# A change to a kernel

A Trainium2 kernel in raw Bass. Each change is traced through the code before it is run; then its result is given, and at the end why.

## The inputs

The reference program's inputs, by name, type and shape:

~~~text
L0_attn_x: float32 [4, 1024, 128]
L0_attn_Wqkv_w: float32 [384, 128]
L0_attn_Wqkv_b: float32 [384]
L0_attn_gn_w: float32 [128]
L0_attn_gn_b: float32 [128]
L0_attn_out_w: float32 [128, 128]
L0_attn_out_b: float32 [128]
L0_ffn_router_w: float32 [16, 128]
L0_ffn_bias: float32 [16]
L0_ffn_gate_w: float32 [16, 128, 128]
L0_ffn_up_w: float32 [16, 128, 128]
L0_ffn_down_w: float32 [16, 128, 128]
L0_ffn_sh_gate_w: float32 [128, 256]
L0_ffn_sh_up_w: float32 [128, 256]
L0_ffn_sh_down_w: float32 [256, 128]
~~~

## The kernel

This version passes the check below. Parts that the changes do not touch are left out, as marked.

~~~python
from contextlib import ExitStack
import concourse.bass as bass
from concourse import mybir
F32 = mybir.dt.float32
F32R = mybir.dt.float32r
ALU = mybir.AluOpType
ACT = mybir.ActivationFunctionType
AX = mybir.AxisListType
P = 128
HEAD = 4
EPS = 1e-5
GROUPS, PER_GROUP = 4, 4
TOP_GROUPS, TOP_K = 2, 4
ROUTED_SCALE = 2.5
SHARED = 2
BLOCK = 512
TILES = BLOCK // P
NEAR_ZERO = 2.0 ** -24
TAKEN = -2.0 ** 126
FIRSTS = (3.0e38, 2.5e38, 2.0e38, 1.5e38)
def macaron_kernel(nc, x, Wqkv_w, Wqkv_b, gn_w, gn_b, out_w, out_b, router_w, bias,
                   gate_w, up_w, down_w, sh_gate_w, sh_up_w, sh_down_w, out):
    BATCH, SEQ, D = x.shape
    E = router_w.shape[0]
    UNITS = SHARED + E
    PAIR = 2 * UNITS
    BT = SEQ // P
    NBLK = BATCH * SEQ // BLOCK
    STEPS = 2 * NBLK
    PAIRS = STEPS // 2
    LAST = PAIRS - 1
    ATT0, ATT1 = 2, BATCH + 2
    LAG = 4
    TS = 2
    SLOTS = 4
    ESEM = 4
    CSEM = 2
    AHEAD = 10
    ROUTE_OPS = 20
    CONSTS = 11
    IDENT_AT = 4
    ATT_OPS = 20
    assert D == P and BT * P == SEQ and NBLK == 2 * BATCH and E == GROUPS * PER_GROUP
    x_v = x.rearrange("b (p j) d -> b p j d", j=BT)
    out_v = out.rearrange("b (p h j) d -> b h p j d", h=2, j=TILES)
    ctx = ExitStack()
    with ctx:
        def sb(name, shape, dt=F32):
            return ctx.enter_context(nc.sbuf_tensor(name, shape, dt))
        def pb(name):
            return ctx.enter_context(nc.psum_tensor(name, [P, 512], F32))
        def sem(name):
            return ctx.enter_context(nc.semaphore(name))
        X = sb("X", [P, BATCH * BT, P])
        W_in = sb("W_in", [P, UNITS, 3, P])
        W_hi = sb("W_hi", [P, UNITS, 3, P], F32R)
        W_lo = sb("W_lo", [P, UNITS, 3, P], F32R)
        XT = sb("XT", [P, BLOCK])
        XT_hi = sb("XT_hi", [P, 2, BLOCK], F32R)
        XT_lo = sb("XT_lo", [P, 2, BLOCK], F32R)
        S = sb("S", [P, 2, BLOCK])
        T = sb("T", [P, TS, BLOCK])
        A = sb("A", [P, SLOTS, BLOCK])
        A_hi = sb("A_hi", [P, SLOTS, BLOCK], F32R)
        A_lo = sb("A_lo", [P, SLOTS, BLOCK], F32R)
        CB = sb("CB", [P, E, BLOCK])
        YT = sb("YT", [P, BLOCK])
        bst = sb("bst", [P, TILES, 6])
        parts = sb("parts", [P, 5, TILES])
        nmean = sb("nmean", [P, TILES])
        vareps = sb("vareps", [P, TILES])
        rstd = sb("rstd", [P, TILES])
        shift = sb("shift", [P, TILES])
        XN = sb("XN", [P, TILES, P])
        lg = sb("lg", [P, TILES, E])
        near = sb("near", [P, TILES, E])
        sil = sb("sil", [P, TILES, E])
        rcl = sb("rcl", [P, TILES, E])
        score = sb("score", [P, TILES, E])
        sel = sb("sel", [P, TILES, E])
        hi2 = sb("hi2", [P, TILES * GROUPS, 2])
        pairs3 = sb("pairs3", [P, TILES * GROUPS, 3])
        gsc = sb("gsc", [P, TILES, GROUPS])
# ... lines 84 to 95 left out
        CT = sb("CT", [E * TILES, P])
# ... lines 97 to 100 left out
        before = sb("before", [P, TILES, GROUPS, GROUPS])
# ... lines 102 to 104 left out
        RT = sb("RT", [P, E])
# ... lines 106 to 124 left out
        XA = sb("XA", [P, BT, P + 1])
        XAT = sb("XAT", [P, BT, P])
        GS = sb("GS", [P, P + 1])
# ... lines 128 to 135 left out
        AT = sb("AT", [P, P + 1])
# ... lines 137 to 159 left out
        combT = nc.dram_tensor("combT", [STEPS, E, BLOCK], F32, kind="Internal").ap()
# ... lines 161 to 175 left out
        logits_done, silu_route, route_seq = sem("logits_done"), sem("silu_route"), sem("route_seq")
# ... lines 177 to 188 left out
        def gate_left(step, w):
            if w < SHARED:
                return silu_done, UNITS * step + w + 1
            return gate_weighted, E * step + w - SHARED + 1
        @block.sync
        def _(sp):
# ... lines 195 to 211 left out
            for dst, src in ((Wq[:, 0:P], Wqkv_w[0:P]),
# ... lines 213 to 221 left out
                sp.dma_start(dst, src).then_inc(small_in, 16)
            def spread_weights(t, first):
                sp.wait_ge(ct_ready, t + 1)
                sp.dma_start(combT[bass.ds(t, 1)].rearrange("o e (j p) -> (o e j) p", p=P),
                             CT[:, :]).then_inc(ct_stored, 16)
                sp.wait_ge(ct_stored, 16 * (t + 1))
                for g in range(E // CSEM):
                    if not first:
                        sp.wait_ge(gate_weighted, E * (t - 1) + (g + 1) * CSEM)
                    src = combT[bass.ds(t, 1), g * CSEM:(g + 1) * CSEM, :]
                    sp.dma_start(CB[:, g * CSEM:(g + 1) * CSEM, :],
                                 src.broadcast_to([P, CSEM, BLOCK])).then_inc(cb_in[g], 16)
            def store(t):
                sp.wait_ge(x_updated, t + 1)
                blk = t - NBLK
                dst = out_v[bass.ds(blk // 2, 1), bass.ds(blk % 2, 1)]
                sp.dma_start(dst.rearrange("b h p j d -> (b h p) j d"),
                             X[:, bass.ds(blk * TILES, TILES), :]).then_inc(stored, 16)
# ... lines 240 to 248 left out
        def _(pool):
            def split_low(unit):
                pool.wait_ge(w_hi_done, unit + 1)
                pool.tensor_tensor(W_lo[:, unit, :, :], W_in[:, unit, :, :],
                                   W_hi[:, unit, :, :].bitcast(F32),
                                   ALU.subtract).then_inc(w_lo_done, 1)
            def split_activations(n, slot):
                pool.wait_ge(high_done, n + 1)
                pool.tensor_tensor(A_lo[:, slot, :], A[:, slot, :], A_hi[:, slot, :].bitcast(F32),
                                   ALU.subtract).then_inc(low_done, 1)
            def step_rstd(t):
                pool.wait_ge(stats_seq, 4 * (t + 1))
                pool.tensor_tensor(rstd[:, :], vareps[:, :], half[:, 0:TILES],
                                   ALU.pow).then_inc(rstd_ready, 1)
                pool.wait_ge(rstd_ready, 2 * t + 1)
                pool.tensor_tensor(shift[:, :], nmean[:, :], rstd[:, :], ALU.mult).then_inc(rstd_ready, 1)
            def next_low(t, q):
                pool.wait_ge(xt_hi_ready, t + 1)
                pool.tensor_tensor(XT_lo[:, q, :], XT[:, :], XT_hi[:, q, :].bitcast(F32),
                                   ALU.subtract).then_inc(xt_lo_ready, 1)
# ... lines 269 to 272 left out
            pool.affine_select(out=ident[:, :], in_=ident[:, :], compare_op=ALU.not_equal, fill=1.0,
                               base=0, pattern=[[-1, P]], channel_multiplier=1).then_inc(const_seq, 1)
            step_rstd(0)
            pool.memset(before[:, :, :, :], 1.0).then_inc(const_seq, 1)
# ... lines 277 to 280 left out
            pool.affine_select(out=before[:, :, :, :], in_=before[:, :, :, :], compare_op=ALU.is_ge,
                               fill=0.0, base=-1, pattern=[[0, TILES], [1, GROUPS], [-1, GROUPS]],
                               channel_multiplier=0).then_inc(const_seq, 1)
            heads = blk1[:, :].rearrange("p (h c) -> p h c", c=HEAD)
            pool.affine_select(out=heads, in_=heads, compare_op=ALU.is_ge, fill=0.0, base=0,
                               pattern=[[-HEAD, P // HEAD], [0, HEAD]],
                               channel_multiplier=1).then_inc(const_seq, 1)
            pool.wait_ge(const_seq, 10)
            pool.affine_select(out=heads, in_=heads, compare_op=ALU.is_ge, fill=0.0, base=HEAD - 1,
                               pattern=[[HEAD, P // HEAD], [0, HEAD]],
                               channel_multiplier=-1).then_inc(const_seq, 1)
            def pair(p, first, attention, last):
                n = PAIR * p
                for u in range(PAIR):
                    w, s = u % UNITS, u // UNITS
                    early = first and s == 0
                    if early and u < 3:
                        split_low(2 * SHARED + 2 * u)
                        split_low(2 * SHARED + 2 * u + 1)
                    if early and w == 1:
                        step_rstd(1)
                    if w == 13 and not last:
                        step_rstd(2 * p + s + 2)
                    if w == (7 if early else 1) and not (last and s == 1):
                        next_low(2 * p + s + 1, (s + 1) % 2)
                    if attention and u == 3:
                        pool.wait_ge(att_seq, ATT_OPS * (p - ATT0) + 4)
                        pool.tensor_tensor(arstd[:, :], avar[:, :], half[:, :],
                                           ALU.pow).then_inc(att_pow, 1)
                        pool.wait_ge(att_pow, 3 * (p - ATT0) + 1)
                        pool.tensor_tensor(ashift[:, :], anmean[:, :], arstd[:, :],
                                           ALU.mult).then_inc(att_pow, 1)
                    if attention and u == 27:
                        pool.wait_ge(att_seq, ATT_OPS * (p - ATT0) + 15)
                        pool.tensor_tensor(grstd[:, :], gvar[:, :], half[:, 0:1],
                                           ALU.pow).then_inc(att_pow, 1)
                    if not (first and u == 0):
                        split_activations(n + u - 1, (u - 1) % SLOTS)
            for unit in range(2 * SHARED):
                split_low(unit)
            pool.wait_ge(route_seq, ROUTE_OPS)
            pair(0, True, False, False)
            for p in range(1, ATT0):
# ... lines 324 to 331 left out
        def _(pe):
            def product(dst, hi_w, lo_w, hi_x, lo_x, start, stop):
                pe.matmul(dst, hi_w, hi_x, start=start, stop=False)
                pe.matmul(dst, lo_w, hi_x, start=False, stop=False)
                return pe.matmul(dst, hi_w, lo_x, start=False, stop=stop)
            def down(n, u, t):
                w = u % UNITS
                if w == 0 and not (isinstance(t, int) and t == 0):
                    pe.wait_ge(y_copied, t)
                pe.wait_ge(low_done, n + u + 1)
                product(yP[:, :], W_hi[:, w, 2, :], W_lo[:, w, 2, :], A_hi[:, u % SLOTS, :],
                        A_lo[:, u % SLOTS, :], w == 0, w == UNITS - 1).then_inc(down_done, 1)
            def transpose_back(t):
                pe.wait_ge(y_copied, t + 1)
                for j in range(TILES):
                    mm = pe.transpose(backP[:, j * P:(j + 1) * P], YT[:, j * P:(j + 1) * P], ident[:, :])
                mm.then_inc(y_back, 1)
            def transpose_next(t):
                pe.wait_ge(xn_ready, 2 * (t + 1))
                if not (isinstance(t, int) and t == 0):
                    pe.wait_ge(ct_ready, t)
                for j in range(TILES):
                    mm = pe.transpose(prepP[:, j * P:(j + 1) * P], XN[:, j, :], ident[:, :])
                mm.then_inc(xt_done, 1)
            def logits(t):
                pe.wait_ge(xt_ready, t + 1)
                for j in range(TILES):
                    mm = pe.matmul(prepP[:, j * E:(j + 1) * E], XT[:, j * P:(j + 1) * P], RT[:, :],
                                   start=True, stop=True)
                mm.then_inc(logits_done, 1)
            def transpose_weights(t):
                pe.wait_ge(route_seq, ROUTE_OPS * (t + 1))
                pe.transpose(prepP[:, 0:P], comb[:, :], ident[:, :]).then_inc(ct_done, 1)
            def attention_stage(u, b):
# ... lines 366 to 372 left out
                if u in (9, 12):
                    g = (u - 9) // 3
                    if g == 0:
                        pe.wait_ge(x_updated, 2 * (b + ATT0))
                    else:
                        pe.wait_ge(att_act, 6 * b + 2)
                    for j in range(TILES):
# ... lines 380 to 417 left out
                            mm = pe.matmul(bank[:, j * P:(j + 1) * P], XAT[:, g * TILES + j, :], Bm[:, :],
                                           start=True, stop=True)
                        mm.then_inc(att_pe, 1)
            def pair(p, first, attention, last, after=False):
                n, t0 = PAIR * p, 2 * p
                for u in range(PAIR + (LAG if last else 0)):
                    w, s = u % UNITS, u // UNITS
                    if u < PAIR:
                        if first and u < UNITS:
                            if u < AHEAD:
                                pe.wait_ge(w_lo_done, u + 1)
                            else:
                                pe.wait_ge(w_lo_late, u + 1 - AHEAD)
                        if w == 0:
                            pe.wait_ge(xt_lo_ready, t0 + s + 1)
                        left = gate_left(t0 + (u - 2) // UNITS, (u - 2) % UNITS)
                        for i, (dst, done, left) in enumerate(((gateP[u % 2], gate_done, left),
                                                               (upP[u % 2], up_done, (mul_done, n + u - 1)))):
                            if not (first and u < 2):
                                pe.wait_ge(*left)
                            product(dst[:, :], W_hi[:, w, i, :], W_lo[:, w, i, :], XT_hi[:, s, :],
                                    XT_lo[:, s, :], True, True).then_inc(done, 1)
                    if not (first and u < LAG):
                        down(n, u - LAG, t0 + (u - LAG) // UNITS)
                    if w == 6 and not (first and s == 0):
                        if attention and s == 1:
                            pe.wait_ge(att_act, 6 * (p - ATT0) + 3)
                        if s == 0 and after:
                            pe.wait_ge(attended, 2 * (p - ATT0 + 1))
                        transpose_back(t0 + s - 1)
                    if first and u == 1:
                        transpose_weights(0)
                    if first and u == 6:
                        pe.wait_ge(small_in, 16 * 10)
                        for i, matrix in enumerate((Wk_in, Wv_in, Wo_in)):
                            mm = pe.transpose(attP[:, i * P:(i + 1) * P], matrix[:, :], ident[:, :])
                        mm.then_inc(setup_psum, 1)
                    early = first and s == 0
                    if early and w == 5:
                        transpose_next(1)
                    if not (last and s >= 1):
                        if w == (7 if early else 1):
                            logits(t0 + s + 1)
                        if w == (16 if early else 11):
                            transpose_weights(t0 + s + 1)
                    if w == 17 and not last:
                        transpose_next(t0 + s + 2)
                    if attention:
                        attention_stage(u, p - ATT0)
            pe.wait_ge(const_seq, IDENT_AT)
            pe.wait_ge(router_in, 16)
            pe.transpose(attP[:, 3 * P:3 * P + E], R_in[:, :], ident[0:E, 0:E]).then_inc(setup_psum, 1)
            transpose_next(0)
            pe.wait_ge(setup_sb, 1)
            logits(0)
            pair(0, True, False, False)
            for p in range(1, ATT0):
                pair(p, False, False, False)
            with pe.Fori(ATT0, ATT1) as p:
                pair(p, False, True, False, True)
            for p in range(ATT1, LAST):
                pair(p, False, False, False, p == ATT1)
            pair(LAST, False, False, True)
            transpose_back(STEPS - 1)
        @block.scalar
        def _(act):
            def split_high(unit):
                if unit == 0:
                    act.wait_ge(w_in[0], 48)
                if unit >= SHARED and (unit - SHARED) % ESEM == 0:
                    act.wait_ge(w_in[1 + (unit - SHARED) // ESEM], 48)
                act.copy(W_hi[:, unit, :, :], W_in[:, unit, :, :]).then_inc(w_hi_done, 1)
            def copy_y(t):
                act.wait_ge(down_done, UNITS * (t + 1))
                act.copy(YT[:, :], yP[:, :]).then_inc(y_copied, 1)
            def normalise(t, blk, part):
                act.wait_ge(rstd_ready, 2 * (t + 1))
                for j in range(part * TILES // 2, (part + 1) * TILES // 2):
                    ins = act.activation(XN[:, j, :], X[:, bass.ds(blk * TILES + j, 1), :]
                                         .rearrange("p o d -> p (o d)"), ACT.Identity,
                                         scale=rstd[:, j:j + 1], bias=shift[:, j:j + 1])
                ins.then_inc(xn_ready, 1)
            def next_high(t, q):
                act.wait_ge(xt_ready, t + 1)
                act.copy(XT_hi[:, q, :], XT[:, :]).then_inc(xt_hi_ready, 1)
            def route_silu(t):
                act.wait_ge(route_seq, ROUTE_OPS * t + 2)
                act.activation(sil[:, :, :], lg[:, :, :], ACT.Silu).then_inc(silu_route, 1)
            def copy_weights(t):
                act.wait_ge(ct_done, t + 1)
                if not (isinstance(t, int) and t == 0):
                    act.wait_ge(ct_stored, 16 * t)
                act.copy(CT[:, :], prepP[0:E * TILES, 0:P]).then_inc(ct_ready, 1)
# ... lines 511 to 528 left out
                    act.wait_ge(att_pe, 12 * b + 6)
                    act.copy(AT[:, :], attP[:, 0:P + 1]).then_inc(att_act, 1)
                    act.copy(Am[:, :], attP[:, 2 * P:3 * P]).then_inc(att_act, 1)
                if u == 32:
                    act.wait_ge(att_pe, 12 * b + 10)
                    act.copy(Bm[:, :], attP[:, 0:P]).then_inc(att_act, 1)
            def pair(p, first, attention, last):
                n, t0 = PAIR * p, 2 * p
                for u in range(PAIR + (LAG + 1 if last else 0)):
                    w, s = u % UNITS, u // UNITS
                    if w == LAG and not (first and s == 0):
                        copy_y(t0 + s - 1)
                    if u < PAIR:
                        act.wait_ge(gate_done, n + u + 1)
                        if w < SHARED:
                            if not (first and u < 2):
                                act.wait_ge(mul_done, n + u - 1)
                            dst = S[:, u % 2, :]
                        else:
                            dst = gateP[u % 2][:, :]
                        act.activation(dst, gateP[u % 2][:, :], ACT.Silu).then_inc(silu_done, 1)
                    if first and u == 1:
                        copy_weights(0)
                    if first and u == 7:
                        act.wait_ge(setup_psum, 2)
                        for i, matrix in enumerate((WkT, WvT, WoT)):
                            act.copy(matrix[:, :], attP[:, i * P:(i + 1) * P]).then_inc(setup_sb, 1)
                    if first and u + AHEAD < UNITS:
                        split_high(u + AHEAD)
                    if u <= PAIR and not (first and u == 0):
                        v = u - 1
                        act.wait_ge(mul_done, n + v + 1)
                        if not (first and v < SLOTS):
                            act.wait_ge(down_done, n + v + 1 - SLOTS)
                        act.copy(A_hi[:, v % SLOTS, :], A[:, v % SLOTS, :]).then_inc(high_done, 1)
                    early = first and s == 0
                    if early and w in (2, 3):
                        normalise(1, 1, w - 2)
                    if not (last and s >= 1):
                        if w == (6 if early else 0):
                            next_high(t0 + s + 1, (s + 1) % 2)
                        if w == (9 if early else 3):
                            route_silu(t0 + s + 1)
                        if w == (17 if early else 12):
                            copy_weights(t0 + s + 1)
                    if w in (14, 16) and not last:
                        normalise(t0 + s + 2, 2 * ((p + 1) % BATCH) + s, w // 2 - 7)
                    if attention:
                        attention_stage(u, p - ATT0)
            act.wait_ge(const_seq, 2)
            act.activation(warm[:, :], half[:, 0:1], ACT.Silu)
            normalise(0, 0, 0)
            normalise(0, 0, 1)
            act.wait_ge(setup_psum, 1)
            act.copy(RT[:, :], attP[:, 3 * P:3 * P + E]).then_inc(setup_sb, 1)
            next_high(0, 0)
            for unit in range(SHARED):
                split_high(unit)
            route_silu(0)
            for unit in range(SHARED, AHEAD):
                split_high(unit)
            pair(0, True, False, False)
            for p in range(1, ATT0):
                pair(p, False, False, False)
            with act.Fori(ATT0, ATT1) as p:
                pair(p, False, True, False)
            for p in range(ATT1, LAST):
                pair(p, False, False, False)
            pair(LAST, False, False, True)
        @block.vector
        def _(dve):
            def merge_stats(seq, base, halves, nmean_out, var_out, tmp):
                dve.wait_ge(seq, base + 1)
                dve.tensor_tensor(tmp[:, 0, :], halves[:, :, 1], halves[:, :, 4], ALU.add)
                dve.tensor_tensor(tmp[:, 1, :], halves[:, :, 1], halves[:, :, 4], ALU.subtract)
                dve.tensor_tensor(tmp[:, 2, :], halves[:, :, 2], halves[:, :, 5], ALU.add).then_inc(seq, 1)
                dve.wait_ge(seq, base + 2)
                dve.tensor_scalar(nmean_out, tmp[:, 0, :], -0.5, None, ALU.mult)
                dve.scalar_tensor_tensor(tmp[:, 3, :], tmp[:, 1, :], 0.25, tmp[:, 1, :], ALU.mult, ALU.mult)
                dve.tensor_scalar(tmp[:, 4, :], tmp[:, 2, :], 1.0 / P, EPS, ALU.mult,
                                  ALU.add).then_inc(seq, 1)
                dve.wait_ge(seq, base + 3)
                dve.tensor_tensor(var_out, tmp[:, 3, :], tmp[:, 4, :], ALU.add).then_inc(seq, 1)
            def split_low(unit):
                dve.wait_ge(w_hi_done, unit + 1)
                dve.tensor_tensor(W_lo[:, unit, :, :], W_in[:, unit, :, :],
                                  W_hi[:, unit, :, :].bitcast(F32), ALU.subtract).then_inc(w_lo_late, 1)
            def stats(t, blk):
                for j in range(TILES):
                    ins = dve.bn_stats(bst[:, j, :], X[:, bass.ds(blk * TILES + j, 1), :]
                                       .rearrange("p o d -> p (o d)"))
                ins.then_inc(stats_seq, 1)
                merge_stats(stats_seq, 4 * t, bst, nmean[:, :], vareps[:, :], parts)
            def next_full(t):
                dve.wait_ge(xt_done, t + 1)
                if not (isinstance(t, int) and t == 0):
                    dve.wait_ge(xt_lo_ready, t)
                dve.tensor_copy(XT[:, :], prepP[:, :]).then_inc(xt_ready, 1)
            G16 = TILES * GROUPS
            comb_v = comb[:, 0:E * TILES].rearrange("p (e j) -> p j e", j=TILES)
            def route(t, part):
                base = ROUTE_OPS * t
                sel4 = sel[:, :, :].rearrange("p t (g i) -> p (t g) i", i=PER_GROUP)
                if part == 0:
                    dve.wait_ge(logits_done, t + 1)
                    flat = prepP[:, 0:TILES * E]
                    near_f = near[:, :, :].rearrange("p t e -> p (t e)")
                    dve.tensor_scalar(near_f, flat, 1.0, 1.0, ALU.add,
                                      ALU.is_equal).then_inc(route_seq, 1)
                    dve.wait_ge(route_seq, base + 1)
                    dve.scalar_tensor_tensor(lg[:, :, :].rearrange("p t e -> p (t e)"), near_f, NEAR_ZERO,
                                             flat, ALU.mult, ALU.add).then_inc(route_seq, 1)
                    dve.wait_ge(route_seq, base + 2)
                    dve.reciprocal(rcl[:, :, :], lg[:, :, :]).then_inc(route_seq, 1)
                if part == 1:
                    dve.wait_ge(silu_route, t + 1)
                    dve.wait_ge(route_seq, base + 3)
                    dve.tensor_tensor(score[:, :, :], sil[:, :, :], rcl[:, :, :],
                                      ALU.mult).then_inc(route_seq, 1)
                    dve.wait_ge(route_seq, base + 4)
                    dve.tensor_tensor(sel[:, :, :], score[:, :, :],
                                      ebias[:, :].unsqueeze(1).broadcast_to([P, TILES, E]), ALU.add).then_inc(route_seq, 1)
                if part == 2:
                    dve.wait_ge(route_seq, base + 5)
                    dve.tensor_tensor(hi2[:, :, :], sel4[:, :, 0:2], sel4[:, :, 2:4],
                                      ALU.max).then_inc(route_seq, 1)
                    dve.tensor_tensor(pairs3[:, :, 0:2], sel4[:, :, 0:2], sel4[:, :, 2:4],
                                      ALU.add).then_inc(route_seq, 1)
                    dve.wait_ge(route_seq, base + 6)
                    dve.tensor_tensor(pairs3[:, :, 2], hi2[:, :, 0], hi2[:, :, 1],
                                      ALU.add).then_inc(route_seq, 1)
                    dve.wait_ge(route_seq, base + 8)
                    dve.tensor_reduce(gsc[:, :, :].rearrange("p t g -> p (t g)"), pairs3[:, :, :],
                                      AX.X, ALU.max).then_inc(route_seq, 1)
                if part == 3:
                    dve.wait_ge(route_seq, base + 9)
                    other = gsc[:, :, :].unsqueeze(2).broadcast_to([P, TILES, GROUPS, GROUPS])
                    own = gsc[:, :, :].unsqueeze(3).broadcast_to([P, TILES, GROUPS, GROUPS])
                    dve.tensor_tensor(ahead[:, :, :, 0, :], other, own, ALU.is_gt).then_inc(route_seq, 1)
                    dve.tensor_tensor(eq[:, :, :, :], other, own, ALU.is_equal).then_inc(route_seq, 1)
                    dve.wait_ge(route_seq, base + 11)
                    dve.tensor_tensor(ahead[:, :, :, 1, :], eq[:, :, :, :], before[:, :, :, :],
                                      ALU.mult).then_inc(route_seq, 1)
                    dve.wait_ge(route_seq, base + 12)
                    dve.tensor_reduce(grank[:, :], ahead[:, :, :, :, :].rearrange("p t g a h -> p (t g) (a h)"),
                                      AX.X, ALU.add).then_inc(route_seq, 1)
                if part == 4:
                    dve.wait_ge(route_seq, base + 13)
                    dve.tensor_scalar(gmask[:, :], grank[:, :], float(TOP_GROUPS), None,
                                      ALU.is_lt).then_inc(route_seq, 1)
                    dve.wait_ge(route_seq, base + 14)
                    gm = gmask[:, :].unsqueeze(2).broadcast_to([P, G16, PER_GROUP])
                    pk = picked[:, :, :].rearrange("p t (g i) -> p (t g) i", i=PER_GROUP)
                    dve.tensor_tensor(pk, sel4, gm, ALU.mult).then_inc(route_seq, 1)
                    dve.wait_ge(route_seq, base + 15)
                    gm = gmask[:, :].rearrange("p (t g) -> p t g", g=GROUPS).unsqueeze(3)
                    gm = gm.broadcast_to([P, TILES, GROUPS, PER_GROUP])
                    pk = picked[:, :, :].rearrange("p t (g i) -> p t g i", i=PER_GROUP)
                    mk = masked[:, :, 8 - TOP_K:].rearrange("p t (g i) -> p t g i", i=PER_GROUP)
                    dve.scalar_tensor_tensor(mk, gm, -1.0, pk, ALU.add, ALU.add).then_inc(route_seq, 1)
                if part == 5:
                    for j in range(TILES):
                        ins = dve.max(top8[:, j, :], masked[:, j, :])
                    ins.then_inc(route_seq, 1)
                if part == 6:
                    for j in range(TILES):
                        ins = dve.match_replace(left8[:, j, :], top8[:, j, :], masked[:, j, :], TAKEN)
                    ins.then_inc(route_seq, 1)
                if part == 7:
                    dve.wait_ge(route_seq, base + 18)
                    dve.scalar_tensor_tensor(wsel[:, :, :], left8[:, :, 8 - TOP_K:], TAKEN, score[:, :, :],
                                             ALU.is_equal, ALU.mult).then_inc(route_seq, 1)
                    dve.wait_ge(route_seq, base + 19)
                    dve.tensor_reduce(wsum[:, :], wsel[:, :, :], AX.X, ALU.add).then_inc(norm_seq, 1)
                    dve.wait_ge(norm_seq, 3 * t + 1)
                    dve.tensor_scalar(wsum[:, :], wsum[:, :], 1e-20, None, ALU.add).then_inc(norm_seq, 1)
                    dve.wait_ge(norm_seq, 3 * t + 2)
                    dve.reciprocal(wrec[:, :], wsum[:, :]).then_inc(norm_seq, 1)
                    dve.wait_ge(norm_seq, 3 * t + 3)
                    rec = wrec[:, :].unsqueeze(2).broadcast_to([P, TILES, E])
                    dve.scalar_tensor_tensor(comb_v, wsel[:, :, :], ROUTED_SCALE, rec,
                                             ALU.mult, ALU.mult).then_inc(route_seq, 1)
            def residual(t, blk):
                dve.wait_ge(y_back, t + 1)
                xb = X[:, bass.ds(blk * TILES, TILES), :].rearrange("p j d -> p (j d)")
                dve.scalar_tensor_tensor(xb, backP[:, :], 0.5, xb, ALU.mult,
                                         ALU.add).then_inc(x_updated, 1)
            def attention_stage(u, b):
                v = ATT_OPS * b
                if u < 3:
                    if u == 0:
                        dve.wait_ge(x_updated, 2 * b + 2)
                    for j in range(3 * u, min(3 * u + 3, BT)):
                        ins = dve.bn_stats(ast[:, j, :], X[:, bass.ds(b * BT + j, 1), :]
                                           .rearrange("p o d -> p (o d)"))
                    if u == 2:
                        ins.then_inc(att_seq, 1)
                        merge_stats(att_seq, v, ast, anmean[:, :], avar[:, :], aparts)
                if u == 11:
                    dve.wait_ge(att_act, 6 * b + 1)
                    dve.tensor_scalar(s_row[:, :], ones[:, :], GS[:, P:P + 1], None,
                                      ALU.mult).then_inc(att_seq, 1)
                    dve.tensor_scalar(Gc[:, P:P + 1], GS[:, P:P + 1], 1.0 / SEQ, None, ALU.mult)
                    dve.tensor_scalar(nmu[:, :], GS[:, P:P + 1], -1.0 / SEQ / SEQ, None, ALU.mult)
                    dve.tensor_scalar(Gn[:, :], GS[:, 0:P], 1.0 / SEQ, None, ALU.mult).then_inc(att_seq, 1)
                if u == 14:
                    dve.wait_ge(att_pe, 12 * b + 4)
                    dve.wait_ge(att_seq, v + 6)
                    dve.scalar_tensor_tensor(P1[:, :], bvb[:, :], GS[:, P:P + 1], attP[:, 0:P],
                                             ALU.mult, ALU.add)
                    dve.scalar_tensor_tensor(rv[:, :], bvb[:, :], float(SEQ), attP[:, P:2 * P],
                                             ALU.mult, ALU.add).then_inc(att_seq, 1)
# ... lines 741 to 765 left out
                    dve.wait_ge(att_pe, 12 * b + 9)
                    dve.tensor_scalar(gvar[:, :], attP[:, 3 * P:3 * P + 1], EPS, None,
                                      ALU.add).then_inc(att_seq, 1)
                if u == 29:
                    dve.wait_ge(att_pow, 3 * b + 3)
                    dve.tensor_tensor(gsc1[:, :], grstd[:, :], gw[:, :], ALU.mult).then_inc(att_seq, 1)
                    dve.wait_ge(att_seq, v + 16)
                    dve.tensor_tensor(gms[:, :], gmean[:, :], gsc1[:, :], ALU.mult)
                    dve.tensor_scalar(ATs[:, :], AT[:, 0:P], gsc1[:, :], None, ALU.mult).then_inc(att_seq, 1)
                    dve.wait_ge(att_seq, v + 17)
                    dve.tensor_tensor(gsh[:, :], gb[:, :], gms[:, :], ALU.subtract).then_inc(att_seq, 1)
                    dve.wait_ge(att_seq, v + 18)
                    dve.scalar_tensor_tensor(z1[:, :], AT[:, P:P + 1], gsc1[:, :], gsh[:, :],
                                             ALU.mult, ALU.add).then_inc(z_ready, 1)
                    dve.wait_ge(z_ready, b + 1)
                    dve.tensor_scalar(zb[:, :], ones[:, :], z1[:, :], None, ALU.mult).then_inc(att_seq, 1)
                if u == 33:
                    dve.wait_ge(att_pe, 12 * b + 10)
                    dve.wait_ge(att_act, 6 * b + 6)
                    dve.tensor_tensor(brow[:, :], attP[:, P:2 * P], bob[:, :], ALU.add).then_inc(att_seq, 1)
                if u == 34:
                    dve.wait_ge(att_seq, v + 20)
                    for g in range(BT // TILES):
                        xb = X[:, bass.ds(b * BT + g * TILES, TILES), :]
                        dve.tensor_tensor(xb, xb, brow[:, :].unsqueeze(1).broadcast_to([P, TILES, P]),
                                          ALU.add).then_inc(row_added, 1)
                if u == 35:
                    for g, bank in enumerate((attP, backP)):
                        xb = X[:, bass.ds(b * BT + g * TILES, TILES), :].rearrange("p j d -> p (j d)")
                        dve.wait_ge(att_pe, 12 * b + 11 + g)
                        dve.wait_ge(row_added, 2 * b + 1 + g)
                        dve.tensor_tensor(xb, bank[:, :], xb, ALU.add).then_inc(attended, 1)
            def weight(t, u, w):
                e = w - SHARED
                if e % CSEM == 0:
                    dve.wait_ge(cb_in[e // CSEM], 16 * (t + 1))
                dve.tensor_tensor(T[:, u % TS, :], gateP[u % 2][:, :], CB[:, e, :],
                                  ALU.mult).then_inc(gate_weighted, 1)
            def pair(p, first, attention, last):
                n, t0 = PAIR * p, 2 * p
                for u in range(PAIR):
                    w, s = u % UNITS, u // UNITS
                    early = first and s == 0
                    if w in ((13, 14) if early else (7, 8)) and not (last and s == 1):
                        dve.wait_ge(route_seq, ROUTE_OPS * (t0 + s + 1) + (16 if w in (7, 13) else 17))
                    dve.wait_ge(silu_done, n + u + 1)
                    if w < SHARED:
                        gated = S[:, u % 2, :]
                    else:
                        weight(t0 + s, u, w)
                        gated = T[:, u % TS, :]
                        dve.wait_ge(gate_weighted, E * (t0 + s) + w - SHARED + 1)
                    dve.wait_ge(up_done, n + u + 1)
                    if not (first and u < SLOTS):
                        dve.wait_ge(low_done, n + u + 1 - SLOTS)
                    dve.tensor_tensor(A[:, u % SLOTS, :], upP[u % 2][:, :], gated,
                                      ALU.mult).then_inc(mul_done, 1)
                    if w == 7 and not (first and s == 0):
                        residual(t0 + s - 1, 2 * ((p - 1 + s) % BATCH) + (1 - s))
                    if early and w == 0:
                        dve.wait_ge(x_second, 16)
                        stats(1, 1)
                    if not (last and s == 1):
                        at = 6 if early else 0
                        if w == at:
                            next_full(t0 + s + 1)
                        if at + 2 <= w < at + 10:
                            route(t0 + s + 1, w - at - 2)
                    if w == 12 and not last:
                        if early:
                            dve.wait_ge(x_rest, 16 * (BATCH - 1))
                        dve.wait_ge(mul_done, n + u + 1)
                        stats(t0 + s + 2, 2 * ((p + 1) % BATCH) + s)
                    if first and u + AHEAD < UNITS:
                        split_low(u + AHEAD)
                    if first and u == PAIR - 1:
                        dve.tensor_scalar(blkm[:, :], blk1[:, :], 1.0 / HEAD, None,
                                          ALU.mult).then_inc(attended, 2)
                    if attention:
                        attention_stage(u, p - ATT0)
            dve.memset(comb[:, :], 0.0)
            for i, first_value in enumerate(FIRSTS):
                dve.memset(masked[:, :, i], first_value)
            dve.wait_ge(x_first, 16)
            stats(0, 0)
            next_full(0)
            dve.wait_ge(xt_hi_ready, 1)
            dve.tensor_tensor(XT_lo[:, 0, :], XT[:, :], XT_hi[:, 0, :].bitcast(F32),
                              ALU.subtract).then_inc(xt_lo_ready, 1)
            dve.wait_ge(ebias_in, 16)
            dve.wait_ge(const_seq, CONSTS)
            for part in range(8):
                if part in (5, 6):
                    dve.wait_ge(route_seq, 16 if part == 5 else 17)
                route(0, part)
            pair(0, True, False, False)
            for p in range(1, ATT0):
                pair(p, False, False, False)
            with dve.Fori(ATT0, ATT1) as p:
                pair(p, False, True, False)
            for p in range(ATT1, LAST):
                pair(p, False, False, False)
            pair(LAST, False, False, True)
            residual(STEPS - 1, NBLK - 1)
_INS = ["L0_attn_x", "L0_attn_Wqkv_w", "L0_attn_Wqkv_b", "L0_attn_gn_w", "L0_attn_gn_b",
        "L0_attn_out_w", "L0_attn_out_b", "L0_ffn_router_w", "L0_ffn_bias", "L0_ffn_gate_w",
        "L0_ffn_up_w", "L0_ffn_down_w", "L0_ffn_sh_gate_w", "L0_ffn_sh_up_w", "L0_ffn_sh_down_w"]
_OUTS = [((4, 1024, 128), "float32")]
def kernel(**inputs):
    import numpy as _np
    import concourse.bacc as _bacc
    from concourse import mybir as _mybir
    from concourse.bass_utils import run_bass_kernel_spmd as _run
    nc = _bacc.Bacc("TRN2", target_bir_lowering=False, num_devices=1)
    arrays, args = {}, []
    for name in _INS:
        a = _np.ascontiguousarray(inputs[name])
        arrays[f"in_{name}_dram"] = a
        args.append(nc.dram_tensor(f"in_{name}_dram", a.shape, _mybir.dt.from_np(a.dtype), kind="ExternalInput").ap())
    for i, (shape, dtype) in enumerate(_OUTS):
        dt = _mybir.dt.from_np(_np.dtype(dtype))
        args.append(nc.dram_tensor(f"out_{i}_dram", shape, dt, kind="ExternalOutput").ap())
    macaron_kernel(nc, *args)
    r = _run(nc, [arrays], core_ids=[0])
    got = tuple(r.results[0][f"out_{i}_dram"] for i in range(len(_OUTS)))
    return got[0]
~~~

## The check

Each version is built for the chip and then run in the instruction-level simulator with its race detector on. The run must end, and the outputs must be finite and agree with the reference within bounds. A version can fail by a data race, a semaphore race, a deadlock, NaN or inf, wrong values, a read of memory that it has not written, or a refusal by the build. The simulator fills memory that was never written with NaN and refuses most reads of bytes that still belong to an earlier tile.

## Change 1, to the kernel above

~~~diff
--- before.py
+++ after.py
@@ -37,6 +37,7 @@
     CSEM = 2
     AHEAD = 10
     ROUTE_OPS = 20
+    ROUTE_EARLY = {8: (0, 1), 9: (2,), 10: (3, 4), 11: (5,), 12: (6,), 13: (7,), 14: (8,), 15: (9,)}
     CONSTS = 11
     IDENT_AT = 4
     ATT_OPS = 20
@@ -458,7 +459,7 @@
                     if not (last and s >= 1):
                         if w == (7 if early else 1):
                             logits(t0 + s + 1)
-                        if w == (16 if early else 11):
+                        if w == (16 if early else 13):
                             transpose_weights(t0 + s + 1)
                     if w == 17 and not last:
                         transpose_next(t0 + s + 2)
@@ -569,7 +570,7 @@
                             next_high(t0 + s + 1, (s + 1) % 2)
                         if w == (9 if early else 3):
                             route_silu(t0 + s + 1)
-                        if w == (17 if early else 12):
+                        if w == (17 if early else 14):
                             copy_weights(t0 + s + 1)
                     if w in (14, 16) and not last:
                         normalise(t0 + s + 2, 2 * ((p + 1) % BATCH) + s, w // 2 - 7)
@@ -638,9 +639,10 @@
                     dve.wait_ge(route_seq, base + 1)
                     dve.scalar_tensor_tensor(lg[:, :, :].rearrange("p t e -> p (t e)"), near_f, NEAR_ZERO,
                                              flat, ALU.mult, ALU.add).then_inc(route_seq, 1)
+                if part == 1:
                     dve.wait_ge(route_seq, base + 2)
                     dve.reciprocal(rcl[:, :, :], lg[:, :, :]).then_inc(route_seq, 1)
-                if part == 1:
+                if part == 2:
                     dve.wait_ge(silu_route, t + 1)
                     dve.wait_ge(route_seq, base + 3)
                     dve.tensor_tensor(score[:, :, :], sil[:, :, :], rcl[:, :, :],
@@ -648,34 +650,35 @@
                     dve.wait_ge(route_seq, base + 4)
                     dve.tensor_tensor(sel[:, :, :], score[:, :, :],
                                       ebias[:, :].unsqueeze(1).broadcast_to([P, TILES, E]), ALU.add).then_inc(route_seq, 1)
-                if part == 2:
+                if part == 3:
                     dve.wait_ge(route_seq, base + 5)
                     dve.tensor_tensor(hi2[:, :, :], sel4[:, :, 0:2], sel4[:, :, 2:4],
                                       ALU.max).then_inc(route_seq, 1)
                     dve.tensor_tensor(pairs3[:, :, 0:2], sel4[:, :, 0:2], sel4[:, :, 2:4],
                                       ALU.add).then_inc(route_seq, 1)
-                    dve.wait_ge(route_seq, base + 6)
+                if part == 4:
+                    dve.wait_ge(route_seq, base + 7)
                     dve.tensor_tensor(pairs3[:, :, 2], hi2[:, :, 0], hi2[:, :, 1],
                                       ALU.add).then_inc(route_seq, 1)
                     dve.wait_ge(route_seq, base + 8)
                     dve.tensor_reduce(gsc[:, :, :].rearrange("p t g -> p (t g)"), pairs3[:, :, :],
                                       AX.X, ALU.max).then_inc(route_seq, 1)
-                if part == 3:
                     dve.wait_ge(route_seq, base + 9)
                     other = gsc[:, :, :].unsqueeze(2).broadcast_to([P, TILES, GROUPS, GROUPS])
                     own = gsc[:, :, :].unsqueeze(3).broadcast_to([P, TILES, GROUPS, GROUPS])
                     dve.tensor_tensor(ahead[:, :, :, 0, :], other, own, ALU.is_gt).then_inc(route_seq, 1)
                     dve.tensor_tensor(eq[:, :, :, :], other, own, ALU.is_equal).then_inc(route_seq, 1)
+                if part == 5:
                     dve.wait_ge(route_seq, base + 11)
                     dve.tensor_tensor(ahead[:, :, :, 1, :], eq[:, :, :, :], before[:, :, :, :],
                                       ALU.mult).then_inc(route_seq, 1)
                     dve.wait_ge(route_seq, base + 12)
                     dve.tensor_reduce(grank[:, :], ahead[:, :, :, :, :].rearrange("p t g a h -> p (t g) (a h)"),
                                       AX.X, ALU.add).then_inc(route_seq, 1)
-                if part == 4:
                     dve.wait_ge(route_seq, base + 13)
                     dve.tensor_scalar(gmask[:, :], grank[:, :], float(TOP_GROUPS), None,
                                       ALU.is_lt).then_inc(route_seq, 1)
+                if part == 6:
                     dve.wait_ge(route_seq, base + 14)
                     gm = gmask[:, :].unsqueeze(2).broadcast_to([P, G16, PER_GROUP])
                     pk = picked[:, :, :].rearrange("p t (g i) -> p (t g) i", i=PER_GROUP)
@@ -686,15 +689,15 @@
                     pk = picked[:, :, :].rearrange("p t (g i) -> p t g i", i=PER_GROUP)
                     mk = masked[:, :, 8 - TOP_K:].rearrange("p t (g i) -> p t g i", i=PER_GROUP)
                     dve.scalar_tensor_tensor(mk, gm, -1.0, pk, ALU.add, ALU.add).then_inc(route_seq, 1)
-                if part == 5:
+                if part == 7:
                     for j in range(TILES):
                         ins = dve.max(top8[:, j, :], masked[:, j, :])
                     ins.then_inc(route_seq, 1)
-                if part == 6:
+                if part == 8:
                     for j in range(TILES):
                         ins = dve.match_replace(left8[:, j, :], top8[:, j, :], masked[:, j, :], TAKEN)
                     ins.then_inc(route_seq, 1)
-                if part == 7:
+                if part == 9:
                     dve.wait_ge(route_seq, base + 18)
                     dve.scalar_tensor_tensor(wsel[:, :, :], left8[:, :, 8 - TOP_K:], TAKEN, score[:, :, :],
                                              ALU.is_equal, ALU.mult).then_inc(route_seq, 1)
@@ -806,8 +809,8 @@
                 for u in range(PAIR):
                     w, s = u % UNITS, u // UNITS
                     early = first and s == 0
-                    if w in ((13, 14) if early else (7, 8)) and not (last and s == 1):
-                        dve.wait_ge(route_seq, ROUTE_OPS * (t0 + s + 1) + (16 if w in (7, 13) else 17))
+                    if w in ((13, 14) if early else (9, 10)) and not (last and s == 1):
+                        dve.wait_ge(route_seq, ROUTE_OPS * (t0 + s + 1) + (16 if w in (9, 13) else 17))
                     dve.wait_ge(silu_done, n + u + 1)
                     if w < SHARED:
                         gated = S[:, u % 2, :]
@@ -829,8 +832,8 @@
                         at = 6 if early else 0
                         if w == at:
                             next_full(t0 + s + 1)
-                        if at + 2 <= w < at + 10:
-                            route(t0 + s + 1, w - at - 2)
+                        for part in (ROUTE_EARLY.get(w, ()) if early else (w - 2,)):
+                            route(t0 + s + 1, part)
                     if w == 12 and not last:
                         if early:
                             dve.wait_ge(x_rest, 16 * (BATCH - 1))
@@ -854,9 +857,9 @@
                               ALU.subtract).then_inc(xt_lo_ready, 1)
             dve.wait_ge(ebias_in, 16)
             dve.wait_ge(const_seq, CONSTS)
-            for part in range(8):
-                if part in (5, 6):
-                    dve.wait_ge(route_seq, 16 if part == 5 else 17)
+            for part in range(10):
+                if part in (7, 8):
+                    dve.wait_ge(route_seq, 16 if part == 7 else 17)
                 route(0, part)
             pair(0, True, False, False)
             for p in range(1, ATT0):
~~~

### Trace

1. The diff in order.
 - `ROUTE_EARLY` is new: a Python dict from `w` to route parts, with no memory of its own.
 - PE moves steady `transpose_weights` from w 11 to 13 (`comb`, `prepP`, `route_seq`, `ct_done`).
 - ACT moves steady `copy_weights` from w 12 to 14 (`prepP`, `CT`, `ct_ready`, `ct_stored`).
 - `route` is cut into ten parts instead of eight. The instructions stay in their old order, and one wait changes from `base + 6` to `base + 7`.
 - DVE moves the steady top-of-iteration waits from w 7, 8 to 9, 10. The early ones stay at 13, 14.
 - The dispatch becomes `ROUTE_EARLY.get(w, ())` when early, else `(w - 2,)`.
 - The prologue runs `range(10)`, with waits before parts 7 and 8.

2. Sizes. E = 16 and SHARED = 2, so UNITS = 18 and PAIR = 36, with w running 0..17. NBLK = 8, STEPS = 16, PAIRS = 8, LAST = 7, and the dynamic loop covers p = 2..5.

3. Increments of `route_seq` per step, relative to base:
 - part 0 gives 1, 2 (near, lg)
 - part 1 gives 3 (rcl)
 - part 2 gives 4, 5 (score, sel)
 - part 3 gives 6, 7 (hi2, pairs3[0:2])
 - part 4 gives 8, 9, 10, 11 (pairs3[2], gsc, ahead 0, eq)
 - part 5 gives 12, 13, 14 (ahead 1, grank, gmask)
 - part 6 gives 15, 16 (picked, masked)
 - part 7 gives 17 (top8), and part 8 gives 18 (left8)
 - part 9 gives 19 (wsel) and 20 (comb).

 The total is 20, equal to `ROUTE_OPS`.

4. Does each reader still wait for its producer, given that the Trainium skill's VectorE page says the DRAIN does not make a same-engine read-after-write safe? Part 1 waits 2 for lg. Part 2 waits `silu_route` and 3, then 4. Part 3 waits 5. Part 4 waits 7, then 8, then 9. Part 5 waits 11, 12, 13. Part 6 waits 14, 15. Part 9 waits 18, 19 and the `norm_seq` values. The move from 6 to 7 is stricter and is met, since part 3 issues both increments. Only DVE increments this semaphore, so no other engine's increments can fill a count.

5. Parts 7 and 8 hold no wait of their own. Where are masked and top8 covered?
 - Steady: `(16 if w in (9, 13) else 17)` gives 16 at w = 9, where `(w - 2,)` is part 7, and 17 at w = 10, which is part 8. Part 6 ran at w = 8.
 - Early: w = 13 gives 16 and the dict has part 7. w = 14 gives 17 with part 8. Part 6 ran at w = 12.
 - Prologue: 16 before part 7 and 17 before part 8.

 In each case the required count is produced earlier on the DVE queue. The first steady trip is step 2 (p = 0, s = 1): the argument is t = 2, base 40, and the waits ask 56 and 57. These match `ROUTE_OPS * (t0 + s + 1)` = 40 plus 16 and 17.

6. Does `(w - 2,)` misbehave outside 0..9? w = 0, 1 give -2, -1, and w = 12..17 give 10..15. No `if part ==` branch matches, so only the `base` and `sel4` expressions are built. Names local to a branch are also still defined where used: `near_f` and `flat` in part 0, `other` and `own` in part 4, and `gm` rebuilt in part 6. `sel4` sits at the top. `rec` is in part 9.

7. The early table: 8:(0,1), 9:2, 10:(3,4), 11:5, 12:6, 13:7, 14:8, 15:9 covers all ten parts in ascending order. Could part 2 at w = 9 hang on `silu_route` 2? ACT at u = 9 waits gate_done 10, mul_done 9 and down_done 5 before `route_silu(1)`. mul_done 9 is DVE's u = 8. down_done 5 is PE's u = 8, which needs low_done 5 and earlier products. `route_silu(1)` waits route_seq 22, given by part 0 at w = 8. No edge leads back to DVE past its blocked point.

8. Steady silu: part 0 at w = 2 waits logits_done, and PE issues `logits` at w = 1. ACT runs `route_silu` at w = 3, and part 2 is now at w = 4 instead of 3. Does the later reader let `sil` or `lg` be overwritten? The next `sil` write waits the next step's count 2, after this step's part 2 on DVE. The next `lg` write follows part 2's wait for count 3, which covers part 1's read of `lg`, and part 2's wait on `silu_route` proves that ACT has read `lg`.

9. The PE wait at w = 13: `route_seq` 20(t+1) is met by part 9, at DVE w = 11. PE reaches this point after its w = 13 up product, which waits `mul_done, n + u - 1`, the multiply of w = 11. In DVE's iteration 11 the route follows that multiply directly, ahead of `attention_stage`. Could DVE be stuck in an attention wait while PE blocks here? For u = 31 on PE, the multiply of u = 29 is already complete, so all DVE attention work of u ≤ 28 has been passed. Part 9 at u = 29 depends only on DVE's own semaphores, and the `att_pow` wait at u = 29 comes after it. The same holds for u = 13 and DVE u = 11. PE's `attention_stage` is partly left out, but this argument does not need it, as it uses only issue positions and printed waits.

10. ACT at w = 14: `copy_weights` waits ct_done t+1. ACT has already passed gate_done for u = 14, and the PE product of 14 follows the transpose of 13 on its queue, so this settles. `ct_stored` 16t comes from the previous step's SP store. `normalise` for w = 14 now follows in the same iteration. It waits rstd_ready, fed by DVE `stats` at w = 12 and Pool at w = 13, neither of which needs ct_ready.

11. `prepP` occupancy through one step:
 - `next_full` reads it at w = 0
 - logits write it after `xt_ready`
 - part 0 reads it at w = 2
 - the weight transpose writes it after count 20
 - ACT reads it under `ct_done`
 - `transpose_next` at PE w = 17 writes after `pe.wait_ge(ct_ready, t)`.

 With t = t0+s+2, that wait asks for the copy of step t0+s+1, issued by ACT at w = 14. Every change of engine on the bank has a semaphore. This matters because the Trainium skill's PSUM page gives two engines on one bank and quadrant as a collision. ACT needs gate_done 15 to get there, which PE has already given before w = 17.

12. `comb` is read by PE at w = 13 and rewritten by part 9 at w = 11 of the next step. That rewrite follows DVE waits on `up_done` for later units, and those PE products come after the transpose in order; the Trainium skill says matmuls complete in program order. `CT` is guarded by `ct_stored`.

13. SP: `spread_weights` waits ct_ready and then gate_weighted values of the step before, and `weight` waits `cb_in` for the step. ct_ready comes two units later, still before w = 17, while the store it may queue behind waits on a residual at w = 7. The order of these calls on SP is left out, but the ct copy lay after w = 7 before and still does. No wait on SP feeds back into w 11..14 except `ct_stored` of the previous step, which precedes the first `weight` of this step through `cb_in`.

14. Ends. PE and ACT skip with `not (last and s >= 1)`, and DVE skips with `not (last and s == 1)` for both the waits and the route. The last trip is p = 7, s = 0, t = 15: part 9 gives 320, and PE waits 320.

15. Weighing. No printed wait lacks its producer, and the arithmetic is unchanged in content and order. The riskiest access is `dve.max` reading `masked` at the shifted w = 9, closed by the top-of-iteration wait for base + 16. Next is the overwrite of `prepP` by `transpose_next`, closed by `pe.wait_ge(ct_ready, t)`. The forecast is a pass, with small doubt left by the unseen attention and SP lines.

Verdict before the run: it passes the check (chance of passing: 95 in 100).

### Result

The version passed the check. It also gave the right result on a Trainium2 chip.

## Why change 1 passed

A near version deadlocked:

~~~text
DeadlockException: Deadlock detected!
simulate(): machine quiescent with 25 timeline(s) still parked — deadlock:
  core 0 I-1112: parked on SemWait { wait: SyncWait { sync_type: semaphore, id: 142, ant_name: Some("ct_ready"), wait_mode: sem_ge_imm, wait_value: Some(2), wait_reg: None }, receive_overhead_ns: 29 }
  core 0 I-3658: parked on SemWait { wait: SyncWait { sync_type: semaphore, id: 117, ant_name: Some("gate_done"), wait_mode: sem_ge_imm, wait_value: Some(19), wait_reg: None }, receive_overhead_ns: 4 }
[cut]
~~~

From that version to this one:

~~~diff
--- before.py
+++ after.py
@@ -38,4 +38,5 @@
     AHEAD = 10
     ROUTE_OPS = 20
+    ROUTE_EARLY = {8: (0, 1), 9: (2,), 10: (3, 4), 11: (5,), 12: (6,), 13: (7,), 14: (8,), 15: (9,)}
     CONSTS = 11
     IDENT_AT = 4
@@ -459,8 +460,6 @@
                         if w == (7 if early else 1):
                             logits(t0 + s + 1)
-                        if w == 13 and not early:
+                        if w == (16 if early else 13):
                             transpose_weights(t0 + s + 1)
-                    if early and w == 17:
-                        transpose_weights(1)
                     if w == 17 and not last:
                         transpose_next(t0 + s + 2)
@@ -572,8 +571,6 @@
                         if w == (9 if early else 3):
                             route_silu(t0 + s + 1)
-                        if w == 14 and not early:
+                        if w == (17 if early else 14):
                             copy_weights(t0 + s + 1)
-                    if first and u == UNITS:
-                        copy_weights(1)
                     if w in (14, 16) and not last:
                         normalise(t0 + s + 2, 2 * ((p + 1) % BATCH) + s, w // 2 - 7)
@@ -813,6 +810,6 @@
                     w, s = u % UNITS, u // UNITS
                     early = first and s == 0
-                    if w in ((15, 16) if early else (9, 10)) and not (last and s == 1):
-                        dve.wait_ge(route_seq, ROUTE_OPS * (t0 + s + 1) + (16 if w in (9, 15) else 17))
+                    if w in ((13, 14) if early else (9, 10)) and not (last and s == 1):
+                        dve.wait_ge(route_seq, ROUTE_OPS * (t0 + s + 1) + (16 if w in (9, 13) else 17))
                     dve.wait_ge(silu_done, n + u + 1)
                     if w < SHARED:
@@ -836,6 +833,6 @@
                         if w == at:
                             next_full(t0 + s + 1)
-                        if at + 2 <= w < at + 12:
-                            route(t0 + s + 1, w - at - 2)
+                        for part in (ROUTE_EARLY.get(w, ()) if early else (w - 2,)):
+                            route(t0 + s + 1, part)
                     if w == 12 and not last:
                         if early:
~~~

The place most easily broken is the hand-over of `prepP` in the first pair. There PE runs `transpose_next(2)` at w = 17, and its `pe.wait_ge(ct_ready, t)` asks for 2. The second increment comes from ACT's `copy_weights(1)`.

`if w == (17 if early else 14)` puts that copy in ACT's u = 17, behind `gate_done` 18, which PE has issued before it blocks, and behind `mul_done` 17 and `down_done` 13 of the `A_hi` copy, which need no product that PE issues later. Its `ct_done` 2 comes from PE's transpose at w = 16. That transpose needs `route_seq` 40, which `ROUTE_EARLY` supplies at DVE w = 15.

The near version spread ten parts over w = 8 to 17. It ran the PE transpose at w = 17 and the copy under `if first and u == UNITS`, after `act.wait_ge(gate_done, n + u + 1)`, which is 19 there. PE issues product 19 only after `transpose_next(2)`. The message shows both sides: I-1112 parked on `ct_ready` 2, likely PE, and I-3658 on `gate_done` 19, likely ACT.

In steady trips the copy at w = 14 needs no product later than the 15th of that step, again before PE's w = 17.

The deciding rule comes from the code: each queue issues in order, so the copy must sit ahead of any wait for a product that PE issues after `transpose_next`.

The trace in hindsight. The forecast was right. Step 11 decided it for steady trips, through `pe.wait_ge(ct_ready, t)` and ACT's `gate_done` 15. It did not run the first step, where the copy is at w = 17 and the margin is smallest; steps 5 and 7 covered only the early route parts and `route_silu`. That is where the near version stopped.

Step 13 is false in "No wait on SP feeds back into w 11..14 except `ct_stored`": `weight` waits on `cb_in` at w = 12 (e = 10) and w = 14 (e = 12). Those loads follow the previous step's `ct_ready`, so the outcome stands.

Steps 9 and 13 touched left-out attention and SP lines. The result settles both doubts for this version.

To carry over. When a hand-over between two in-order queues is moved to another loop index, check for each first, steady and last trip that the producer's index does not first wait for something that the consumer issues only after its own wait. A peeled first trip with its own indices needs its own check.
